# Tail reordering: warm-up matmuls between PE phases, earlier bias matmuls, fused attention combine, moved hidden bank

A Trainium2 kernel in raw Bass, reviewed for correctness before it was run.

## The reference

~~~python
import numpy as np
import jax
import jax.numpy as jnp
def _softmax(x, axis=-1):
    return jax.nn.softmax(x, axis=axis)
def _gelu(x):
    return jax.nn.gelu(x, approximate=True)
def _silu(x):
    return jax.nn.silu(x)
def _sigmoid(x):
    return jax.nn.sigmoid(x)
def _layernorm(x, axis=-1, eps=1e-05):
    m = jnp.mean(x, axis=axis, keepdims=True)
    v = jnp.var(x, axis=axis, keepdims=True)
    return (x - m) / jnp.sqrt(v + eps)
def _scatter_add(tgt, idx, src, axis=0):
    return tgt.at[idx].add(src)
def _segment_sum(src, seg, n):
    return jax.ops.segment_sum(src, seg, n)
kernel_name = 'mk_metaformer_d1_conv_nchw128_r4_97de3a'
def setup_inputs(seed: int=0):
    np.random.seed(seed)
    _w = jnp.asarray
    def _rec_inputs():
        import jax
        import jax.numpy as jnp
        _gk = jax.random.key(seed)
        x = -0.0002928 + 1 * jax.random.normal(jax.random.fold_in(_gk, 1), (8, 32, 16, 16), jnp.float32)
        return x
    x = _rec_inputs()
    def _L0_conv_setup():
        import jax, jax.numpy as jnp
        import numpy as np
        B, C, H, W = (8, 32, 16, 16)
        def _conv1x1(t, w, b):
            return jnp.einsum('bchw,oc->bohw', t, w) + b[None, :, None, None]
        key = jax.random.key(seed)
        ks = jax.random.split(key, 6)
        s = 1.0 / np.sqrt(C)
        return {'x': jax.random.normal(ks[0], (B, C, H, W), dtype=jnp.float32), 'freq_weights': jnp.ones((C,), dtype=jnp.float32), 'wq': jax.random.normal(ks[1], (C, C), dtype=jnp.float32) * s, 'bq': jnp.zeros((C,), dtype=jnp.float32), 'wk': jax.random.normal(ks[2], (C, C), dtype=jnp.float32) * s, 'bk': jnp.zeros((C,), dtype=jnp.float32), 'wv': jax.random.normal(ks[3], (C, C), dtype=jnp.float32) * s, 'bv': jnp.zeros((C,), dtype=jnp.float32), 'wo': jax.random.normal(ks[4], (C, C), dtype=jnp.float32) * s, 'bo': jnp.zeros((C,), dtype=jnp.float32)}
    _L0_conv_all = _L0_conv_setup()
    _L0_conv_in = {k: v for k, v in _L0_conv_all.items() if k in ('freq_weights', 'wq', 'bq', 'wk', 'bk', 'wv', 'bv', 'wo', 'bo')}
    del _L0_conv_all
    def _L0_ffn_setup():
        import jax, jax.numpy as jnp
        import numpy as np
        B, S, D, E, H, O, K = (128, 512, 32, 16, 128, 32, 8)
        key = jax.random.key(seed)
        k0, k1, k2, k3 = jax.random.split(key, 4)
        x = jax.random.normal(k0, (B, S, D), dtype=jnp.float32)
        gate_w = jax.random.normal(k1, (E, D), dtype=jnp.float32) * (1.0 / np.sqrt(D))
        gate_b = jnp.zeros((E,), dtype=jnp.float32)
        weight1 = jax.random.uniform(k2, (E, D + 1, H), dtype=jnp.float32, minval=-1.0, maxval=1.0) * (1.0 / np.sqrt(D + 1))
        weight2 = jax.random.uniform(k3, (E, H + 1, O), dtype=jnp.float32, minval=-1.0, maxval=1.0) * (1.0 / np.sqrt(H + 1))
        return {'x': x, 'gate_w': gate_w, 'gate_b': gate_b, 'weight1': weight1, 'weight2': weight2}
    _L0_ffn_all = _L0_ffn_setup()
    _L0_ffn_in = {k: v for k, v in _L0_ffn_all.items() if k in ('gate_w', 'gate_b', 'weight1', 'weight2')}
    del _L0_ffn_all
    return {'x': x, 'L0_conv_freq_weights': _L0_conv_in['freq_weights'], 'L0_conv_wq': _L0_conv_in['wq'], 'L0_conv_bq': _L0_conv_in['bq'], 'L0_conv_wk': _L0_conv_in['wk'], 'L0_conv_bk': _L0_conv_in['bk'], 'L0_conv_wv': _L0_conv_in['wv'], 'L0_conv_bv': _L0_conv_in['bv'], 'L0_conv_wo': _L0_conv_in['wo'], 'L0_conv_bo': _L0_conv_in['bo'], 'L0_ffn_gate_w': _L0_ffn_in['gate_w'], 'L0_ffn_gate_b': _L0_ffn_in['gate_b'], 'L0_ffn_weight1': _L0_ffn_in['weight1'], 'L0_ffn_weight2': _L0_ffn_in['weight2']}
def reference(x, L0_conv_freq_weights, L0_conv_wq, L0_conv_bq, L0_conv_wk, L0_conv_bk, L0_conv_wv, L0_conv_bv, L0_conv_wo, L0_conv_bo, L0_ffn_gate_w, L0_ffn_gate_b, L0_ffn_weight1, L0_ffn_weight2):
    import jax
    import jax.numpy as jnp
    def _L0_conv_ref(x, freq_weights, wq, bq, wk, bk, wv, bv, wo, bo):
        import jax, jax.numpy as jnp
        import numpy as np
        B, C, H, W = (8, 32, 16, 16)
        def _conv1x1(t, w, b):
            return jnp.einsum('bchw,oc->bohw', t, w) + b[None, :, None, None]
        b, c, h, w = x.shape
        n = h * w
        fd = jnp.fft.fft2(x, axes=(-2, -1))
        mag = jnp.abs(fd)
        freq_attn = mag * freq_weights[None, :, None, None]
        refined_freq = freq_attn * jnp.exp(1j * jnp.angle(fd))
        refined = jnp.fft.ifft2(refined_freq, axes=(-2, -1)).real.astype(x.dtype)
        q = _conv1x1(refined, wq, bq).reshape(b, c, n)
        k = _conv1x1(refined, wk, bk).reshape(b, c, n)
        v = _conv1x1(refined, wv, bv).reshape(b, c, n)
        scores = jnp.einsum('bcn,bcm->bnm', q, k) / jnp.sqrt(jnp.asarray(c, x.dtype))
        attn = jax.nn.softmax(scores, axis=-1)
        out = jnp.einsum('bnm,bcm->bcn', attn, v).reshape(b, c, h, w)
        return _conv1x1(out, wo, bo)
    def _L0_ffn_ref(x, gate_w, gate_b, weight1, weight2):
        import jax, jax.numpy as jnp
        import numpy as np
        B, S, D, E, H, O, K = (128, 512, 32, 16, 128, 32, 8)
        Bn, Sn, Dn = x.shape
        logits = jnp.einsum('bsd,ed->bse', x, gate_w) + gate_b
        probs = jax.nn.softmax(logits, axis=1)
        vals, idx = jax.lax.top_k(probs.transpose(0, 2, 1), K)
        topv = vals.transpose(0, 2, 1)
        topi = idx.transpose(0, 2, 1)
        flat_idx = topi.reshape(Bn, K * E)
        gathered = jnp.take_along_axis(x, flat_idx[:, :, None], axis=1)
        gathered = gathered.reshape(Bn, K, E, Dn)
        pooled = jnp.einsum('bked,bke->bed', gathered, topv)
        ones = jnp.ones((E, Bn, 1), dtype=x.dtype)
        h = jnp.concatenate([pooled.transpose(1, 0, 2), ones], axis=-1)
        h = jax.nn.gelu(jnp.einsum('ebd,edh->ebh', h, weight1), approximate=False)
        h = jnp.concatenate([h, ones], axis=-1)
        out = jnp.einsum('ebh,eho->ebo', h, weight2)
        out = out.transpose(1, 0, 2)
        weighted = jnp.einsum('beo,bke->bkeo', out, topv).reshape(Bn, K * E, O)
        outputs = jnp.zeros((Bn, Sn, O), dtype=x.dtype)
        outputs = outputs.at[jnp.arange(Bn)[:, None], flat_idx].add(weighted)
        return outputs
    def _gn(v, G=32, eps=1e-05):
        B_, C_, H_, W_ = v.shape
        g = v.reshape(B_, G, C_ // G, H_, W_)
        m = jnp.mean(g, axis=(2, 3, 4), keepdims=True)
        s = jnp.var(g, axis=(2, 3, 4), keepdims=True)
        return ((g - m) / jnp.sqrt(s + eps)).reshape(v.shape)
    def _ln_c(v, eps=1e-06):
        m = jnp.mean(v, axis=1, keepdims=True)
        s = jnp.var(v, axis=1, keepdims=True)
        return (v - m) / jnp.sqrt(s + eps)
    def _ln_t(v, eps=1e-05):
        m = jnp.mean(v, axis=-1, keepdims=True)
        s = jnp.var(v, axis=-1, keepdims=True)
        return (v - m) / jnp.sqrt(s + eps)
    def _to_tokens(v):
        B_, C_, H_, W_ = v.shape
        return v.reshape(B_, C_, H_ * W_).transpose(0, 2, 1)
    def _from_tokens(t, like):
        B_, C_, H_, W_ = like.shape
        return t.transpose(0, 2, 1).reshape(B_, C_, H_, W_)
    x = x + _L0_conv_ref(_ln_c(x), L0_conv_freq_weights, L0_conv_wq, L0_conv_bq, L0_conv_wk, L0_conv_bk, L0_conv_wv, L0_conv_bv, L0_conv_wo, L0_conv_bo)
    t = _to_tokens(x)
    t = t + _L0_ffn_ref(_ln_t(t), L0_ffn_gate_w, L0_ffn_gate_b, L0_ffn_weight1, L0_ffn_weight2)
    x = _from_tokens(t, x)
    return x
_drawn_inputs = setup_inputs
def setup_inputs(seed=0):
    import zlib
    import numpy as np
    out = dict(_drawn_inputs(seed))
    spreads = {'L0_conv_freq_weights': (1.0, 0.2),
     'L0_conv_bq': (0.0, 0.1),
     'L0_conv_bk': (0.0, 0.8),
     'L0_conv_bv': (0.0, 0.1),
     'L0_conv_bo': (0.0, 0.1),
     'L0_ffn_gate_b': (0.0, 0.1)}
    factors = {'L0_ffn_gate_w': 8.0, 'L0_ffn_weight1': 8.0, 'L0_ffn_weight2': 8.0}
    for name, (base, spread) in spreads.items():
        noise = np.random.default_rng([zlib.crc32(name.encode()), seed]).standard_normal(out[name].shape)
        drawn = base * np.exp(spread * noise) if base else spread * noise
        out[name] = jnp.asarray(drawn.astype(out[name].dtype))
    for name, factor in factors.items():
        out[name] = (out[name] * factor).astype(out[name].dtype)
    return out
~~~

## The kernel before

This version passed the check below.

~~~python
from contextlib import ExitStack
import numpy as np
import concourse.bass as bass
from concourse import mybir
B, C, H, W = 8, 32, 16, 16
N = H * W
GROUPS = 2
B4 = B // GROUPS
P = B4 * C
HALF = N // 2
E, K, HID = 16, 8, 128
E4 = P // C
J = E // E4
START_WARM = 6
LOOP_WARM = 0
LN_C_EPS, LN_T_EPS = 1e-6, 1e-5
SCALE = float(C) ** -0.5
P_SCALE = 4096.0
PARTS = 3
NOT_A_LOGIT = float(np.finfo(np.float32).min)
F32 = mybir.dt.float32
BF16 = mybir.dt.bfloat16
F16 = mybir.dt.float16
ALU = mybir.AluOpType
ACT = mybir.ActivationFunctionType
AX = mybir.AxisListType
NORM_COLS = {"center": P, "average": P, "freq": 1, "bq": 1, "bk": 1, "bv": 1, "bo": 1}
PROJ_COLS = {"wq": P, "wk": P, "wv": P, "wo": P, "ident": P}
GATE_COLS = {"gate": GROUPS * P, "gate_b": P, "own_batch": P, "stack": P, "own_slot": P, "own_rows": GROUPS * P}
FFN_COLS = {"w1": J * HID, "w2": E * C, "b1": HID, "expert_of": P, "row_expert": P, "b2": C, "tiled_ident": GROUPS * P}
def columns(cols):
    at, out = 0, {}
    for name, width in cols.items():
        out[name] = slice(at, at + width)
        at += width
    return out, at
def build(nc, x, norm_pack, proj_pack, gate_pack, ffn_pack, out):
    with ExitStack() as ctx:
        def sb(name, shape, dtype=F32):
            return ctx.enter_context(nc.sbuf_tensor(name, shape, dtype))
        def sem(name):
            return ctx.enter_context(nc.semaphore(name))
        def unpack(name, cols):
            where, width = columns(cols)
            tile = sb(name, [P, width])
            return tile, {k: tile[:, s] for k, s in where.items()}
        norm_tile, nw = unpack("norm_tile", NORM_COLS)
        proj_tile, pw = unpack("proj_tile", PROJ_COLS)
        gate_tile, gw = unpack("gate_tile", GATE_COLS)
        ffn_tile, fw = unpack("ffn_tile", FFN_COLS)
        ident = pw["ident"]
        x_sb = sb("x_sb", [P, GROUPS, N])
        eps = sb("eps", [P, 2])
        sq = sb("sq", [P, GROUPS, N])
        log_var = sb("log_var", [P, GROUPS, N])
        rstd = sb("rstd", [P, GROUPS, N])
        y = sb("y", [P, GROUPS, N])
        q = sb("q", [P, GROUPS, N])
        k = sb("k", [P, GROUPS, N])
        wvo = sb("wvo", [P, P])
        bias_out = sb("bias_out", [P, 1])
        x_bias = sb("x_bias", [P, GROUPS, N])
        v = sb("v", [P, GROUPS, 2, B4, C])
        v_rest = sb("v_rest", [P, GROUPS, 2, B4, C])
        v_parts = sb("v_parts", [P, GROUPS, 2, B4, PARTS, C], BF16)
        neg_max = sb("neg_max", [P, B, 2])
        row_sum = sb("row_sum", [P, B, 2])
        row_rcp = sb("row_rcp", [P, B, 2])
        expd = sb("expd", [P, 3, 2, N])
        p_hi = sb("p_hi", [P, 2, 2, N], F16)
        p_lo = sb("p_lo", [P, 2, 2, N], F16)
        attn_sum = sb("attn_sum", [P, GROUPS, 2, B4, C])
        attn = sb("attn", [P, GROUPS, 2, B4, C])
        t = sb("t", [P, GROUPS, N])
        tn = sb("tn", [P, GROUPS, N])
        tn_tok = sb("tn_tok", [P, GROUPS, 2, P])
        ones_row = sb("ones_row", [1, N])
        top = sb("top", [P, K])
        neg_top = sb("neg_top", [P, 1])
        marked = sb("marked", [P, N])
        chosen = sb("chosen", [P, N])
        gexp = sb("gexp", [P, N])
        gsum = sb("gsum", [P, 1])
        grcp = sb("grcp", [P, 1])
        gprob = sb("gprob", [P, N])
        gprobT = sb("gprobT", [P, 2, P])
        pooled = sb("pooled", [P, P])
        pooled_bd = sb("pooled_bd", [P, J, B, E4])
        hidden = sb("hidden", [P, J, B, E4])
        ffn_out = sb("ffn_out", [P, B, J, E4])
        ffn_bd = sb("ffn_bd", [P, GROUPS * P])
        result = sb("result", [P, GROUPS, N])
        warm = sb("warm", [P, 1], BF16)
        bank = [ctx.enter_context(nc.psum_tensor(f"bank{i}", [P, 512], F32)) for i in range(8)]
        xc_ps = [bank[6][:, 0:N], bank[7][:, 0:N]]
        var_ps = [bank[4][:, 0:N], bank[5][:, 0:N]]
        q_ps = [bank[6][:, 0:N], bank[7][:, 0:N]]
        k_ps = [bank[4][:, 0:N], bank[5][:, 0:N]]
        wvo_ps = bank[3][:, 0:P]
        bias_ps = bank[3][:, P:P + 1]
        v_ps = [bank[2][:, 0:2 * P], bank[5][:, 0:2 * P]]
        score_ps = [bank[i][:, :].rearrange("p (h m) -> p h m", h=2) for i in range(B4)]
        turn_ps = [bank[4 + i][:, :].rearrange("p (h n) -> p h n", h=2) for i in range(2)]
        attn_ps = [bank[6 + i][:, 0:4 * PARTS * C].rearrange("p (b h s) -> p b h s", b=2, h=2) for i in range(2)]
        back_ps = [bank[0][:, 0:N], bank[2][:, 0:N]]
        xc2_ps = [bank[1][:, 0:N], bank[3][:, 0:N]]
        var2_ps = [bank[0][:, 0:N], bank[2][:, 0:N]]
        logit_ps = bank[4][:, 0:N]
        tok_ps = bank[0][:, :].rearrange("p (g h c) -> p g h c", g=GROUPS, h=2)
        gpT_ps = bank[5][:, 0:2 * P].rearrange("p (h r) -> p h r", h=2)
        pool_ps = bank[2][:, 0:P]
        stack_ps = bank[3][:, 0:P].rearrange("p (b j e) -> p j b e", b=B, j=J)
        hid_ps = bank[4][:, 0:P]
        eo_ps = bank[5][:, 0:P]
        tiled_ps = bank[6][:, 0:GROUPS * P]
        scat_ps = [bank[0][:, 0:N], bank[1][:, 0:N]]
        warm_ps = bank[7]
        x_in = [sem(f"x_in{g}") for g in range(GROUPS)]
        norm_in, proj_in, gate_in, ffn_in = sem("norm_in"), sem("proj_in"), sem("gate_in"), sem("ffn_in")
        ready = sem("ready")
        xc_done, sq_done, var_done = sem("xc_done"), sem("sq_done"), sem("var_done")
        log_done, rstd_done, y_done = sem("log_done"), sem("rstd_done"), sem("y_done")
        wvo_done, wvo_copied = sem("wvo_done"), sem("wvo_copied")
        qp_done, kp_done, vp_done = sem("qp_done"), sem("kp_done"), sem("vp_done")
        q_done, k_done, v_done = sem("q_done"), sem("k_done"), sem("v_done")
        score_done, max_done, exp_done = sem("score_done"), sem("max_done"), sem("exp_done")
        rcp_done, bias_done = sem("rcp_done"), sem("bias_done")
        turn_done, hi_done, lo_done, attn_done = sem("turn_done"), sem("hi_done"), sem("lo_done"), sem("attn_done")
        split_step, split_done, x_bias_done = sem("split_step"), sem("split_done"), sem("x_bias_done")
        summed, scaled, back_done = sem("summed"), sem("scaled"), sem("back_done")
        t_done, xc2_done, sq2_done, var2_done = sem("t_done"), sem("xc2_done"), sem("sq2_done"), sem("var2_done")
        log2_done, rstd2_done, tn_done = sem("log2_done"), sem("rstd2_done"), sem("tn_done")
        logit_done, top_done, neg_done = sem("logit_done"), sem("top_done"), sem("neg_done")
        mark_done, chosen_done, gexp_done = sem("mark_done"), sem("chosen_done"), sem("gexp_done")
        grcp_done, gprob_done = sem("grcp_done"), sem("gprob_done")
        tok_done, tok_copied, gpT_done, gpT_copied = sem("tok_done"), sem("tok_copied"), sem("gpT_done"), sem("gpT_copied")
        pool_done, pool_copied, stack_done, stack_copied = sem("pool_done"), sem("pool_copied"), sem("stack_done"), sem("stack_copied")
        hid_done, gelu_done, eo_done, eo_copied = sem("hid_done"), sem("gelu_done"), sem("eo_done"), sem("eo_copied")
        tiled_done, tiled_copied, scat_done = sem("tiled_done"), sem("tiled_copied"), sem("scat_done")
        result_done, stored = sem("result_done"), sem("stored")
        x_cm = x.rearrange("(g b) c h w -> g (b c) (h w)", g=GROUPS)
        out_cm = out.rearrange("(g b) c h w -> g (b c) (h w)", g=GROUPS)
        block = ctx.enter_context(nc.Block())
        @block.sync
        def _(sp):
            sp.dma_start(x_sb[:, 0, :], x_cm[0]).then_inc(x_in[0], 16)
            sp.dma_start(x_sb[:, 1, :], x_cm[1]).then_inc(x_in[1], 16)
            sp.dma_start(proj_tile[:, :], proj_pack).then_inc(proj_in, 16)
            sp.dma_start(gate_tile[:, :], gate_pack).then_inc(gate_in, 16)
            sp.dma_start(ffn_tile[:, :], ffn_pack).then_inc(ffn_in, 16)
            sp.wait_ge(result_done, 1)
            sp.dma_start(out_cm[0], result[:, 0, :]).then_inc(stored, 16)
            sp.wait_ge(stored, 16 * GROUPS)
        @block.gpsimd
        def _(pool):
            def step(ins, n):
                ins.then_inc(split_step, 1)
                pool.wait_ge(split_step, n)
            pool.wait_ge(bias_done, 1)
            pool.wait_ge(x_in[0], 16)
            pool.wait_ge(x_in[1], 16)
            for g in range(GROUPS):
                pool.wait_ge(v_done, g + 1)
                part = [v_parts[:, g, :, :, s, :] for s in range(PARTS)]
                step(nc.gpsimd.tensor_tensor(v_rest[:, g], v[:, g], part[0], ALU.subtract), 2 * g + 1)
                step(nc.gpsimd.tensor_copy(part[1], v_rest[:, g]), 2 * g + 2)
                nc.gpsimd.tensor_tensor(part[2], v_rest[:, g], part[1], ALU.subtract).then_inc(split_done, 1)
            nc.gpsimd.tensor_scalar(x_bias[:, :, :], x_sb[:, :, :], bias_out[:, :], 1.0, ALU.add,
                                    ALU.mult).then_inc(x_bias_done, 1)
        @block.scalar
        def _(act):
            act.dma_start(norm_tile[:, :], norm_pack).then_inc(norm_in, 16)
            nc.scalar.preload_act_table_set("natural_log_exp_and_others")
            act.wait_ge(ready, 3)
            for g in range(GROUPS):
                act.wait_ge(xc_done, g + 1)
                nc.scalar.activation(sq[:, g, :], xc_ps[g], ACT.Square).then_inc(sq_done, 1)
            for g in range(GROUPS):
                act.wait_ge(var_done, g + 1)
                nc.scalar.activation(log_var[:, g, :], var_ps[g], ACT.Ln, bias=eps[:, 0:1]).then_inc(log_done, 1)
                act.wait_ge(log_done, g + 1)
                nc.scalar.activation(rstd[:, g, :], log_var[:, g, :], ACT.Exp, scale=-0.5).then_inc(rstd_done, 1)
            for g in range(GROUPS):
                act.wait_ge(kp_done, g + 1)
                nc.scalar.activation(k[:, g, :], k_ps[g], ACT.Identity, bias=nw["bk"]).then_inc(k_done, 1)
            for g in range(GROUPS):
                act.wait_ge(vp_done, g + 1)
                nc.scalar.copy(v_parts[:, g, :, :, 0, :], v_ps[g].rearrange("p (h b c) -> p h b c", h=2, b=B4))
                nc.scalar.copy(v[:, g].rearrange("p h b c -> p (h b c)"), v_ps[g]).then_inc(v_done, 1)
            def exponentials(b):
                act.wait_ge(max_done, b + 1)
                if b >= 3:
                    act.wait_ge(turn_done, b - 2)
                for h in range(2):
                    nc.scalar.activation(expd[:, b % 3, h, :], score_ps[b % B4][:, h, :], ACT.Exp,
                                         bias=neg_max[:, b, h:h + 1],
                                         accum_out=row_sum[:, b, h:h + 1]).then_inc(exp_done, 1)
            def high_part(b):
                act.wait_ge(turn_done, b + 1)
                if b >= 2:
                    act.wait_ge(attn_done, b - 1)
                nc.scalar.activation(p_hi[:, b % 2], turn_ps[b % 2], ACT.Identity,
                                     scale=P_SCALE).then_inc(hi_done, 1)
            def square(g):
                act.wait_ge(xc2_done, g + 1)
                nc.scalar.activation(sq[:, g, :], xc2_ps[g], ACT.Square).then_inc(sq2_done, 1)
            def inverse_deviation(g):
                act.wait_ge(var2_done, g + 1)
                nc.scalar.activation(log_var[:, g, :], var2_ps[g], ACT.Ln, bias=eps[:, 1:2]).then_inc(log2_done, 1)
                act.wait_ge(log2_done, g + 1)
                nc.scalar.activation(rstd[:, g, :], log_var[:, g, :], ACT.Exp, scale=-0.5).then_inc(rstd2_done, 1)
            for b in range(B + 1):
                if b < B:
                    exponentials(b)
                if b >= 1:
                    high_part(b - 1)
                if b == B - 1:
                    square(0)
            inverse_deviation(0)
            square(1)
            inverse_deviation(1)
            act.wait_ge(neg_done, 1)
            act.wait_ge(mark_done, 1)
            nc.scalar.activation(gexp[:, :], logit_ps, ACT.Exp, bias=neg_top[:, :],
                                 accum_out=gsum[:, :]).then_inc(gexp_done, 1)
            act.wait_ge(tok_done, 1)
            nc.scalar.copy(tn_tok[:, :, :, :], tok_ps).then_inc(tok_copied, 1)
            nc.scalar.preload_act_table(ACT.Gelu)
            act.wait_ge(hid_done, 1)
            nc.scalar.activation(hidden[:, :, :, :].rearrange("p j b e -> p (j b e)"), hid_ps,
                                 ACT.Gelu).then_inc(gelu_done, 1)
            act.wait_ge(result_done, 2)
            act.dma_start(out_cm[1], result[:, 1, :]).then_inc(stored, 16)
        @block.vector
        def _(dve):
            nc.vector.memset(warm[:, :], 0.0).then_inc(ready, 1)
            nc.vector.memset(eps[:, 0:1], LN_C_EPS).then_inc(ready, 1)
            nc.vector.memset(eps[:, 1:2], LN_T_EPS).then_inc(ready, 1)
            nc.vector.memset(ones_row[:, :], 1.0).then_inc(ready, 1)
            dve.wait_ge(wvo_done, 1)
            nc.vector.tensor_copy(wvo[:, :], wvo_ps).then_inc(wvo_copied, 1)
            dve.wait_ge(norm_in, 16)
            nc.vector.tensor_scalar(bias_out[:, :], bias_ps, nw["bo"], None, ALU.add).then_inc(bias_done, 1)
            for g in range(GROUPS):
                dve.wait_ge(rstd_done, g + 1)
                nc.vector.scalar_tensor_tensor(y[:, g, :], xc_ps[g], nw["freq"], rstd[:, g, :],
                                               ALU.mult, ALU.mult).then_inc(y_done, 1)
            for g in range(GROUPS):
                dve.wait_ge(qp_done, g + 1)
                nc.vector.tensor_scalar(q[:, g, :], q_ps[g], nw["bq"], SCALE, ALU.add,
                                        ALU.mult).then_inc(q_done, 1)
            def row_maxima(b):
                dve.wait_ge(score_done, b + 1)
                nc.vector.tensor_reduce(neg_max[:, b, :], score_ps[b % B4], AX.X, ALU.max,
                                        negate=True).then_inc(max_done, 1)
            def low_part(b):
                dve.wait_ge(hi_done, b + 1)
                nc.vector.scalar_tensor_tensor(p_lo[:, b % 2].rearrange("p m n -> p (m n)"),
                                               turn_ps[b % 2].rearrange("p m n -> p (m n)"), P_SCALE,
                                               p_hi[:, b % 2].rearrange("p m n -> p (m n)"),
                                               ALU.mult, ALU.subtract).then_inc(lo_done, 1)
            def combine(pair):
                g, bs = 2 * pair // B4, slice(2 * pair % B4, 2 * pair % B4 + 2)
                batches = slice(2 * pair, 2 * pair + 2)
                dve.wait_ge(exp_done, 4 * (pair + 1))
                nc.vector.reciprocal(row_rcp[:, batches, :], row_sum[:, batches, :]).then_inc(rcp_done, 1)
                dve.wait_ge(attn_done, 2 * (pair + 1))
                for b in range(2):
                    ins = nc.vector.tensor_reduce(attn_sum[:, g, :, bs.start + b, :],
                                                  attn_ps[pair % 2][:, b].rearrange("p h (s c) -> p h c s", s=PARTS),
                                                  AX.X, ALU.add)
                ins.then_inc(summed, 1)
                dve.wait_ge(summed, pair + 1)
                dve.wait_ge(rcp_done, pair + 1)
                for b in range(2):
                    ins = nc.vector.tensor_tensor(
                        attn[:, g, :, bs.start + b, :], attn_sum[:, g, :, bs.start + b, :],
                        row_rcp[:, 2 * pair + b, :].unsqueeze(2).to_broadcast([P, 2, C]), ALU.mult)
                ins.then_inc(scaled, 1)
            def add_residual(g):
                dve.wait_ge(back_done, g + 1)
                dve.wait_ge(x_bias_done, 1)
                nc.vector.scalar_tensor_tensor(t[:, g, :], back_ps[g], 1.0 / P_SCALE, x_bias[:, g, :],
                                               ALU.mult, ALU.add).then_inc(t_done, 1)
            def normalise(g):
                dve.wait_ge(rstd2_done, g + 1)
                nc.vector.tensor_tensor(tn[:, g, :], xc2_ps[g], rstd[:, g, :], ALU.mult).then_inc(tn_done, 1)
            row_maxima(0)
            row_maxima(1)
            for b in range(B):
                if b + 2 < B:
                    row_maxima(b + 2)
                low_part(b)
                if b in (2, 4):
                    combine(b // 2 - 1)
                if b == 5:
                    add_residual(0)
                if b == 6:
                    combine(2)
            normalise(0)
            combine(3)
            add_residual(1)
            normalise(1)
            dve.wait_ge(logit_done, 1)
            nc.vector.max(top[:, :], logit_ps).then_inc(top_done, 1)
            dve.wait_ge(top_done, 1)
            nc.vector.tensor_scalar(neg_top[:, :], top[:, 0:1], -1.0, None, ALU.mult).then_inc(neg_done, 1)
            nc.vector.match_replace(marked[:, :], top[:, :], logit_ps, NOT_A_LOGIT).then_inc(mark_done, 1)
            dve.wait_ge(mark_done, 1)
            nc.vector.tensor_scalar(chosen[:, :], marked[:, :], NOT_A_LOGIT, None,
                                    ALU.is_equal).then_inc(chosen_done, 1)
            dve.wait_ge(gexp_done, 1)
            nc.vector.reciprocal(grcp[:, :], gsum[:, :]).then_inc(grcp_done, 1)
            dve.wait_ge(chosen_done, 1)
            dve.wait_ge(grcp_done, 1)
            nc.vector.scalar_tensor_tensor(gprob[:, :], gexp[:, :], grcp[:, :], chosen[:, :],
                                           ALU.mult, ALU.mult).then_inc(gprob_done, 1)
            dve.wait_ge(gpT_done, 1)
            nc.vector.tensor_copy(gprobT[:, :, :], gpT_ps).then_inc(gpT_copied, 1)
            dve.wait_ge(pool_done, 1)
            nc.vector.tensor_tensor(pooled[:, :], pool_ps, gw["own_batch"], ALU.mult).then_inc(pool_copied, 1)
            dve.wait_ge(stack_done, 1)
            nc.vector.tensor_tensor(pooled_bd[:, :, :, :], stack_ps,
                                    gw["own_slot"].rearrange("p (j b e) -> p j b e", j=J, b=B),
                                    ALU.mult).then_inc(stack_copied, 1)
            dve.wait_ge(eo_done, 1)
            nc.vector.tensor_tensor(ffn_out[:, :, :, :].rearrange("p b j e -> p j b e"),
                                    eo_ps.rearrange("p (j b e) -> p j b e", j=J, b=B),
                                    gw["own_slot"].rearrange("p (j b e) -> p j b e", j=J, b=B),
                                    ALU.mult).then_inc(eo_copied, 1)
            dve.wait_ge(tiled_done, 1)
            nc.vector.tensor_tensor(ffn_bd[:, :], tiled_ps, gw["own_rows"], ALU.mult).then_inc(tiled_copied, 1)
            for g in range(GROUPS):
                dve.wait_ge(scat_done, g + 1)
                nc.vector.tensor_tensor(result[:, g, :], scat_ps[g], t[:, g, :], ALU.add).then_inc(result_done, 1)
        @block.tensor
        def _(pe):
            mm = nc.tensor.matmul
            def keep_warm(n):
                for _ in range(n):
                    mm(warm_ps[:, :], warm[:, :].to_broadcast([P, P]), warm[:, :].to_broadcast([P, 512]),
                       start=True, stop=True)
            pe.wait_ge(ready, 1)
            keep_warm(START_WARM)
            pe.wait_ge(norm_in, 16)
            for g in range(GROUPS):
                pe.wait_ge(x_in[g], 16)
                mm(xc_ps[g], nw["center"], x_sb[:, g, :], start=True, stop=True).then_inc(xc_done, 1)
            pe.wait_ge(proj_in, 16)
            mm(bias_ps, pw["wo"], nw["bv"], start=True, stop=True)
            mm(wvo_ps, pw["wv"], pw["wo"], start=True, stop=True).then_inc(wvo_done, 1)
            for g in range(GROUPS):
                pe.wait_ge(sq_done, g + 1)
                mm(var_ps[g], nw["average"], sq[:, g, :], start=True, stop=True).then_inc(var_done, 1)
            for g in range(GROUPS):
                pe.wait_ge(y_done, g + 1)
                mm(q_ps[g], pw["wq"], y[:, g, :], start=True, stop=True).then_inc(qp_done, 1)
                mm(k_ps[g], pw["wk"], y[:, g, :], start=True, stop=True).then_inc(kp_done, 1)
            def values(g):
                pe.wait_ge(wvo_copied, 1)
                if g == 1:
                    pe.wait_ge(k_done, 2)
                for h in range(2):
                    last = mm(v_ps[g][:, h * P:(h + 1) * P], y[:, g, h * HALF:(h + 1) * HALF], wvo[:, :],
                              start=True, stop=True)
                last.then_inc(vp_done, 1)
            def scores(pair):
                g = 2 * pair // B4
                pe.wait_ge(q_done, g + 1)
                pe.wait_ge(k_done, g + 1)
                if pair == 1:
                    pe.wait_ge(v_done, 1)
                    pe.wait_ge(bias_done, 1)
                for h in range(2):
                    for b in (2 * pair, 2 * pair + 1):
                        b4 = b % B4
                        if g and h == 0:
                            pe.wait_ge(exp_done, 2 * (b4 + 1))
                        rows = slice(C * b4, C * (b4 + 1))
                        s = mm(score_ps[b4][:, h, :], q[rows, g, h * HALF:(h + 1) * HALF], k[rows, g, :],
                               start=True, stop=True)
                        if h == 1:
                            s.then_inc(score_done, 1)
            def turn(b):
                pe.wait_ge(exp_done, 2 * (b + 1))
                if b == 1:
                    pe.wait_ge(v_done, 2)
                if b >= 2:
                    pe.wait_ge(lo_done, b - 1)
                for h in range(2):
                    for m in range(2):
                        last = nc.tensor.transpose(turn_ps[b % 2][:, m, h * HALF:(h + 1) * HALF],
                                                   expd[:, b % 3, h, m * HALF:(m + 1) * HALF], ident)
                last.then_inc(turn_done, 1)
            def attend(b):
                g, b4, pair = b // B4, b % B4, b // 2
                if b % B4 == 0:
                    pe.wait_ge(split_done, g + 1)
                if b % 2 == 0 and pair >= 2:
                    pe.wait_ge(summed, pair - 1)
                pe.wait_ge(lo_done, b + 1)
                for h in range(2):
                    terms = [(part, m) for m in range(2) for part in (p_hi, p_lo)]
                    for i, (part, m) in enumerate(terms):
                        last = mm(attn_ps[pair % 2][:, b % 2, h, :],
                                  part[:, b % 2, m, h * HALF:(h + 1) * HALF],
                                  v_parts[:, g, m, b4].rearrange("p s c -> p (s c)"),
                                  start=(i == 0), stop=(i == len(terms) - 1))
                last.then_inc(attn_done, 1)
            def turn_back(g):
                pe.wait_ge(scaled, 2 * (g + 1))
                pe.wait_ge(exp_done, 2 * B4 + 2 * (1 if g == 0 else 3))
                for h in range(2):
                    last = nc.tensor.transpose(back_ps[g][:, h * HALF:(h + 1) * HALF],
                                               attn[:, g, h].rearrange("p b c -> p (b c)"), ident)
                last.then_inc(back_done, 1)
            def centre(g):
                pe.wait_ge(t_done, g + 1)
                pe.wait_ge(exp_done, 2 * B4 + 2 * (2 if g == 0 else 4))
                mm(xc2_ps[g], nw["center"], t[:, g, :], start=True, stop=True).then_inc(xc2_done, 1)
            def variance(g):
                pe.wait_ge(sq2_done, g + 1)
                mm(var2_ps[g], nw["average"], sq[:, g, :], start=True, stop=True).then_inc(var2_done, 1)
            scores(0)
            values(0)
            values(1)
            scores(1)
            for b in range(B):
                turn(b)
                if b in (1, 3):
                    scores(b // 2 + 2)
                if b == 5:
                    turn_back(0)
                if b == 6:
                    centre(0)
                keep_warm(LOOP_WARM)
                if b >= 1:
                    attend(b - 1)
            attend(B - 1)
            variance(0)
            turn_back(1)
            centre(1)
            variance(1)
            pe.wait_ge(gate_in, 16)
            pe.wait_ge(ready, 4)
            pe.wait_ge(lo_done, B)
            mm(logit_ps, gw["gate_b"][0:1, :], ones_row[:, :], start=True, stop=False)
            for g in range(GROUPS):
                pe.wait_ge(tn_done, g + 1)
                last = mm(logit_ps, gw["gate"][:, g * P:(g + 1) * P], tn[:, g, :],
                          start=False, stop=(g == GROUPS - 1))
            last.then_inc(logit_done, 1)
            for g in range(GROUPS):
                for h in range(2):
                    last = nc.tensor.transpose(tok_ps[:, g, h, :], tn[:, g, h * HALF:(h + 1) * HALF], ident)
            last.then_inc(tok_done, 1)
            pe.wait_ge(gprob_done, 1)
            for h in range(2):
                last = nc.tensor.transpose(gpT_ps[:, h, :], gprob[:, h * HALF:(h + 1) * HALF], ident)
            last.then_inc(gpT_done, 1)
            pe.wait_ge(gpT_copied, 1)
            pe.wait_ge(tok_copied, 1)
            for g in range(GROUPS):
                rows = slice(g * B4 * E, (g + 1) * B4 * E)
                for h in range(2):
                    last = mm(pool_ps[:, rows], tn_tok[:, g, h, :], gprobT[:, h, rows],
                              start=(h == 0), stop=(h == 1))
            last.then_inc(pool_done, 1)
            pe.wait_ge(pool_copied, 1)
            mm(bank[3][:, 0:P], gw["stack"], pooled[:, :], start=True, stop=True).then_inc(stack_done, 1)
            pe.wait_ge(ffn_in, 16)
            mm(hid_ps, fw["b1"][0:E, :], fw["expert_of"][0:E, :], start=True, stop=False, skip_group_check=True)
            mm(tiled_ps, fw["row_expert"][0:E, :], fw["b2"][0:E, :].unsqueeze(1).to_broadcast([E, B, C]),
               start=True, stop=False)
            pe.wait_ge(stack_copied, 1)
            for j in range(J):
                last = mm(hid_ps[:, j * B * E4:(j + 1) * B * E4], fw["w1"][:, j * HID:(j + 1) * HID],
                          pooled_bd[:, j, :, :].rearrange("p b e -> p (b e)"),
                          start=False, stop=(j == J - 1), skip_group_check=True)
            last.then_inc(hid_done, 1)
            pe.wait_ge(gelu_done, 1)
            for j in range(J):
                cols = slice(j * B * E4, (j + 1) * B * E4)
                last = mm(eo_ps[:, cols], fw["w2"][:, j * P:(j + 1) * P],
                          hidden[:, j, :, :].rearrange("p b e -> p (b e)"), start=True, stop=True)
            last.then_inc(eo_done, 1)
            pe.wait_ge(eo_copied, 1)
            mm(tiled_ps, ffn_out[:, :, :, :].rearrange("p b j e -> p (b j e)"), fw["tiled_ident"],
               start=False, stop=True).then_inc(tiled_done, 1)
            pe.wait_ge(tiled_copied, 1)
            for g in range(GROUPS):
                mm(scat_ps[g], ffn_bd[:, g * P:(g + 1) * P], gprob[:, :],
                   start=True, stop=True).then_inc(scat_done, 1)
def block_diagonal(w):
    r, c = w.shape
    d = np.zeros((B4, r, B4, c), w.dtype)
    for b4 in range(B4):
        d[b4, :, b4, :] = w
    return d.reshape(B4 * r, B4 * c)
def packed(cols, parts):
    where, width = columns(cols)
    a = np.zeros((P, width), np.float32)
    for name, part in parts.items():
        a[0:part.shape[0], where[name]] = part
    return a
def kernel(x, L0_conv_freq_weights, L0_conv_wq, L0_conv_bq, L0_conv_wk, L0_conv_bk, L0_conv_wv, L0_conv_bv,
           L0_conv_wo, L0_conv_bo, L0_ffn_gate_w, L0_ffn_gate_b, L0_ffn_weight1, L0_ffn_weight2):
    import concourse.bacc as bacc
    from concourse.bass_utils import run_bass_kernel_spmd
    f = lambda a: np.asarray(a)
    eye = np.eye(C, dtype=np.float32)
    average = block_diagonal(np.full((C, C), 1.0 / C, np.float32))
    per_channel = lambda a: np.tile(f(a), B4).reshape(P, 1)
    row = np.arange(P)
    gate = np.zeros((P, GROUPS, GROUPS, B4 * E), np.float32)
    for g in range(GROUPS):
        gate[:, g, g, :] = block_diagonal(f(L0_ffn_gate_w).T)
    slot = np.zeros((E4, C, J, B, E4), np.float32)
    for e4 in range(E4):
        slot[e4, :, :, :, e4] = 1.0
    expert = np.zeros((J, E4, J, B, E4), np.float32)
    for e in range(E):
        expert[e // E4, e % E4, e // E4, :, e % E4] = 1.0
    w1, w2 = f(L0_ffn_weight1), f(L0_ffn_weight2)
    arrays = {
        "x": np.ascontiguousarray(f(x)),
        "norm_pack": packed(NORM_COLS, {
            "center": np.eye(P, dtype=np.float32) - average, "average": average,
            "freq": per_channel(L0_conv_freq_weights), "bq": per_channel(L0_conv_bq),
            "bk": per_channel(L0_conv_bk), "bv": per_channel(L0_conv_bv), "bo": per_channel(L0_conv_bo)}),
        "proj_pack": packed(PROJ_COLS, {
            "wq": block_diagonal(f(L0_conv_wq).T), "wk": block_diagonal(f(L0_conv_wk).T),
            "wv": block_diagonal(f(L0_conv_wv)), "wo": block_diagonal(f(L0_conv_wo).T),
            "ident": np.eye(P, dtype=np.float32)}),
        "gate_pack": packed(GATE_COLS, {
            "gate": gate.reshape(P, GROUPS * P), "gate_b": np.tile(f(L0_ffn_gate_b), B).reshape(1, P),
            "own_batch": (row[:, None] // C == (row[None, :] // E) % B4).astype(np.float32),
            "stack": np.tile(eye, (B4, B4)),
            "own_slot": slot.reshape(P, P),
            "own_rows": (row[:, None] // E == np.arange(GROUPS * P)[None, :] // C).astype(np.float32)}),
        "ffn_pack": packed(FFN_COLS, {
            "w1": w1[:, 0:C, :].reshape(J, E4, C, HID).transpose(1, 2, 0, 3).reshape(P, J * HID),
            "w2": w2[:, 0:HID, :].transpose(1, 0, 2).reshape(HID, E * C),
            "b1": w1[:, C, :], "expert_of": expert.reshape(E, P),
            "row_expert": np.tile(np.eye(E, dtype=np.float32), (1, B)),
            "b2": w2[:, HID, :], "tiled_ident": np.tile(eye, (E4, B))}),
    }
    nc = bacc.Bacc("TRN2", target_bir_lowering=False, num_devices=1)
    args = [nc.dram_tensor(n, a.shape, F32, kind="ExternalInput").ap() for n, a in arrays.items()]
    out = nc.dram_tensor("out", (B, C, H, W), F32, kind="ExternalOutput").ap()
    build(nc, *args, out)
    r = run_bass_kernel_spmd(nc, [arrays], core_ids=[0])
    return r.results[0]["out"]
~~~

## The change

The change shortens the latency-bound stretches of the kernel. Dummy matmuls (`keep_warm`) fill PE waits before the query/key projection and throughout the tail, so that the PE clock does not drop back. The variance matmuls no longer wait for the projection weights, and the gate and expert bias matmuls are issued early, with `hid_ps` moved to bank 1. Each pair's two reductions and two scalings in `combine` become one instruction each over a small shared `attn_sum`, and `normalise(0)` moves behind `add_residual(1)`.

~~~diff
--- before.py
+++ after.py
@@ -12,8 +12,9 @@
 E4 = P // C
 J = E // E4
 START_WARM = 6
 LOOP_WARM = 0
+TAIL_WARM = (1, 2, 1, 2, 5, 1, 1, 1, 1, 1, 1)
 LN_C_EPS, LN_T_EPS = 1e-6, 1e-5
 SCALE = float(C) ** -0.5
 P_SCALE = 4096.0
 PARTS = 3
@@ -68,9 +69,9 @@
         row_rcp = sb("row_rcp", [P, B, 2])
         expd = sb("expd", [P, 3, 2, N])
         p_hi = sb("p_hi", [P, 2, 2, N], F16)
         p_lo = sb("p_lo", [P, 2, 2, N], F16)
-        attn_sum = sb("attn_sum", [P, GROUPS, 2, B4, C])
+        attn_sum = sb("attn_sum", [P, 2, 2, C])
         attn = sb("attn", [P, GROUPS, 2, B4, C])
         t = sb("t", [P, GROUPS, N])
         tn = sb("tn", [P, GROUPS, N])
         tn_tok = sb("tn_tok", [P, GROUPS, 2, P])
@@ -109,9 +110,9 @@
         tok_ps = bank[0][:, :].rearrange("p (g h c) -> p g h c", g=GROUPS, h=2)
         gpT_ps = bank[5][:, 0:2 * P].rearrange("p (h r) -> p h r", h=2)
         pool_ps = bank[2][:, 0:P]
         stack_ps = bank[3][:, 0:P].rearrange("p (b j e) -> p j b e", b=B, j=J)
-        hid_ps = bank[4][:, 0:P]
+        hid_ps = bank[1][:, 0:P]
         eo_ps = bank[5][:, 0:P]
         tiled_ps = bank[6][:, 0:GROUPS * P]
         scat_ps = [bank[0][:, 0:N], bank[1][:, 0:N]]
         warm_ps = bank[7]
@@ -264,20 +265,16 @@
                 batches = slice(2 * pair, 2 * pair + 2)
                 dve.wait_ge(exp_done, 4 * (pair + 1))
                 nc.vector.reciprocal(row_rcp[:, batches, :], row_sum[:, batches, :]).then_inc(rcp_done, 1)
                 dve.wait_ge(attn_done, 2 * (pair + 1))
-                for b in range(2):
-                    ins = nc.vector.tensor_reduce(attn_sum[:, g, :, bs.start + b, :],
-                                                  attn_ps[pair % 2][:, b].rearrange("p h (s c) -> p h c s", s=PARTS),
-                                                  AX.X, ALU.add)
-                ins.then_inc(summed, 1)
+                nc.vector.tensor_reduce(attn_sum[:, :, :, :].rearrange("p b h c -> p (b h) c"),
+                                        attn_ps[pair % 2].rearrange("p b h (s c) -> p (b h) c s", s=PARTS),
+                                        AX.X, ALU.add).then_inc(summed, 1)
                 dve.wait_ge(summed, pair + 1)
                 dve.wait_ge(rcp_done, pair + 1)
-                for b in range(2):
-                    ins = nc.vector.tensor_tensor(
-                        attn[:, g, :, bs.start + b, :], attn_sum[:, g, :, bs.start + b, :],
-                        row_rcp[:, 2 * pair + b, :].unsqueeze(2).to_broadcast([P, 2, C]), ALU.mult)
-                ins.then_inc(scaled, 1)
+                nc.vector.tensor_tensor(attn[:, g, :, bs, :].rearrange("p h b c -> p b h c"), attn_sum[:, :, :, :],
+                                        row_rcp[:, batches, :].unsqueeze(3).to_broadcast([P, 2, 2, C]),
+                                        ALU.mult).then_inc(scaled, 1)
             def add_residual(g):
                 dve.wait_ge(back_done, g + 1)
                 dve.wait_ge(x_bias_done, 1)
                 nc.vector.scalar_tensor_tensor(t[:, g, :], back_ps[g], 1.0 / P_SCALE, x_bias[:, g, :],
@@ -296,11 +293,11 @@
                 if b == 5:
                     add_residual(0)
                 if b == 6:
                     combine(2)
-            normalise(0)
             combine(3)
             add_residual(1)
+            normalise(0)
             normalise(1)
             dve.wait_ge(logit_done, 1)
             nc.vector.max(top[:, :], logit_ps).then_inc(top_done, 1)
             dve.wait_ge(top_done, 1)
@@ -345,14 +342,15 @@
             pe.wait_ge(norm_in, 16)
             for g in range(GROUPS):
                 pe.wait_ge(x_in[g], 16)
                 mm(xc_ps[g], nw["center"], x_sb[:, g, :], start=True, stop=True).then_inc(xc_done, 1)
+            for g in range(GROUPS):
+                pe.wait_ge(sq_done, g + 1)
+                mm(var_ps[g], nw["average"], sq[:, g, :], start=True, stop=True).then_inc(var_done, 1)
             pe.wait_ge(proj_in, 16)
             mm(bias_ps, pw["wo"], nw["bv"], start=True, stop=True)
             mm(wvo_ps, pw["wv"], pw["wo"], start=True, stop=True).then_inc(wvo_done, 1)
-            for g in range(GROUPS):
-                pe.wait_ge(sq_done, g + 1)
-                mm(var_ps[g], nw["average"], sq[:, g, :], start=True, stop=True).then_inc(var_done, 1)
+            keep_warm(1)
             for g in range(GROUPS):
                 pe.wait_ge(y_done, g + 1)
                 mm(q_ps[g], pw["wq"], y[:, g, :], start=True, stop=True).then_inc(qp_done, 1)
                 mm(k_ps[g], pw["wk"], y[:, g, :], start=True, stop=True).then_inc(kp_done, 1)
@@ -435,59 +433,70 @@
                     centre(0)
                 keep_warm(LOOP_WARM)
                 if b >= 1:
                     attend(b - 1)
+            keep_warm(TAIL_WARM[0])
             attend(B - 1)
             variance(0)
-            turn_back(1)
-            centre(1)
-            variance(1)
             pe.wait_ge(gate_in, 16)
+            pe.wait_ge(ffn_in, 16)
             pe.wait_ge(ready, 4)
             pe.wait_ge(lo_done, B)
+            pe.wait_ge(summed, B4 - 1)
             mm(logit_ps, gw["gate_b"][0:1, :], ones_row[:, :], start=True, stop=False)
-            for g in range(GROUPS):
-                pe.wait_ge(tn_done, g + 1)
-                last = mm(logit_ps, gw["gate"][:, g * P:(g + 1) * P], tn[:, g, :],
-                          start=False, stop=(g == GROUPS - 1))
-            last.then_inc(logit_done, 1)
+            mm(tiled_ps, fw["row_expert"][0:E, :], fw["b2"][0:E, :].unsqueeze(1).to_broadcast([E, B, C]),
+               start=True, stop=False)
+            turn_back(1)
+            keep_warm(TAIL_WARM[1])
+            centre(1)
+            pe.wait_ge(tn_done, 1)
+            mm(logit_ps, gw["gate"][:, 0:P], tn[:, 0, :], start=False, stop=False)
+            keep_warm(TAIL_WARM[2])
+            variance(1)
+            keep_warm(TAIL_WARM[3])
+            pe.wait_ge(tn_done, 2)
+            mm(logit_ps, gw["gate"][:, P:2 * P], tn[:, 1, :], start=False, stop=True).then_inc(logit_done, 1)
             for g in range(GROUPS):
                 for h in range(2):
                     last = nc.tensor.transpose(tok_ps[:, g, h, :], tn[:, g, h * HALF:(h + 1) * HALF], ident)
             last.then_inc(tok_done, 1)
+            mm(hid_ps, fw["b1"][0:E, :], fw["expert_of"][0:E, :], start=True, stop=False, skip_group_check=True)
+            keep_warm(TAIL_WARM[4])
             pe.wait_ge(gprob_done, 1)
             for h in range(2):
                 last = nc.tensor.transpose(gpT_ps[:, h, :], gprob[:, h * HALF:(h + 1) * HALF], ident)
             last.then_inc(gpT_done, 1)
+            keep_warm(TAIL_WARM[5])
             pe.wait_ge(gpT_copied, 1)
             pe.wait_ge(tok_copied, 1)
             for g in range(GROUPS):
                 rows = slice(g * B4 * E, (g + 1) * B4 * E)
                 for h in range(2):
                     last = mm(pool_ps[:, rows], tn_tok[:, g, h, :], gprobT[:, h, rows],
                               start=(h == 0), stop=(h == 1))
             last.then_inc(pool_done, 1)
+            keep_warm(TAIL_WARM[6])
             pe.wait_ge(pool_copied, 1)
             mm(bank[3][:, 0:P], gw["stack"], pooled[:, :], start=True, stop=True).then_inc(stack_done, 1)
-            pe.wait_ge(ffn_in, 16)
-            mm(hid_ps, fw["b1"][0:E, :], fw["expert_of"][0:E, :], start=True, stop=False, skip_group_check=True)
-            mm(tiled_ps, fw["row_expert"][0:E, :], fw["b2"][0:E, :].unsqueeze(1).to_broadcast([E, B, C]),
-               start=True, stop=False)
+            keep_warm(TAIL_WARM[7])
             pe.wait_ge(stack_copied, 1)
             for j in range(J):
                 last = mm(hid_ps[:, j * B * E4:(j + 1) * B * E4], fw["w1"][:, j * HID:(j + 1) * HID],
                           pooled_bd[:, j, :, :].rearrange("p b e -> p (b e)"),
                           start=False, stop=(j == J - 1), skip_group_check=True)
             last.then_inc(hid_done, 1)
+            keep_warm(TAIL_WARM[8])
             pe.wait_ge(gelu_done, 1)
             for j in range(J):
                 cols = slice(j * B * E4, (j + 1) * B * E4)
                 last = mm(eo_ps[:, cols], fw["w2"][:, j * P:(j + 1) * P],
                           hidden[:, j, :, :].rearrange("p b e -> p (b e)"), start=True, stop=True)
             last.then_inc(eo_done, 1)
+            keep_warm(TAIL_WARM[9])
             pe.wait_ge(eo_copied, 1)
             mm(tiled_ps, ffn_out[:, :, :, :].rearrange("p b j e -> p (b j e)"), fw["tiled_ident"],
                start=False, stop=True).then_inc(tiled_done, 1)
+            keep_warm(TAIL_WARM[10])
             pe.wait_ge(tiled_copied, 1)
             for g in range(GROUPS):
                 mm(scat_ps[g], ffn_bd[:, g * P:(g + 1) * P], gprob[:, :],
                    start=True, stop=True).then_inc(scat_done, 1)
~~~

## The check

The check is the build for the chip, then a run in the instruction-level simulator with its race detector on. The run must end, and the outputs must be finite and agree with the reference within bounds. The ways it can end:

A. it passes
B. a data race: two accesses to the same memory (SBUF, PSUM or DRAM) that nothing orders, a PSUM bank conflict among them
C. a semaphore race: a wait that different increments can meet, or an increment or clear that is not ordered with a wait and can change what the wait sees
D. deadlock or hang: instructions wait on each other for ever, whether the build finds the cycle, the simulator stops, or the run times out
E. NaN or inf turns up in an output or on the way
F. wrong values: finite, but they differ from the reference by more than the check allows
G. a read of memory that was never written or still holds another tile's data, or an access out of bounds
H. the build refuses the kernel: no space, an operand or instruction that the hardware rules do not allow, or a check of the builder such as low-precision accumulation
I. the chip stops the program with an error

## The review, before the run

**Greatest risk: the bank the dummy matmuls write.** `keep_warm` writes `warm_ps[:, :]`, and `warm_ps = bank[7]`, so every call overwrites all 512 columns with zeros under `start=True`. Bank 7 also holds `xc_ps[1]`, `q_ps[1]` and `attn_ps[1]`. In the old version the only non-empty call was `keep_warm(START_WARM)`, before anything lived there. Each new call needs bank 7 to be dead.

*`keep_warm(1)` after the `wvo_ps` matmul.*
- `xc_ps[1]` has two readers. The ScalarE `Square` is covered by `pe.wait_ge(sq_done, g + 1)`.
- The second reader is VectorE: `scalar_tensor_tensor(y[:, g, :], xc_ps[g], nw["freq"], rstd[:, g, :], ...)`, behind `rstd_done` 2.
- PE waits on `y_done` only after the dummy matmul.
- VectorE's knowledge of PE reaches at most `var_done` 2 (through ScalarE) and `wvo_done` 1. Both are incremented by matmuls issued before the dummy one, which increments nothing.
- So the PE write and the VectorE read of bank 7, columns 0:256, are unordered.
- In likely timing, PE needs only three short matmuls after `var_ps[1]`, while ScalarE still has Ln and Exp to run. The zeros land first, `y[:, 1, :]` becomes zero, and batches 4 to 7 lose their attention input.

*`keep_warm(TAIL_WARM[0])` before `attend(B - 1)`.*
- The loop's last trip ran `attend(6)`: pair 3, `attn_ps[1][:, 0]`, bank 7 columns 0:192.
- Its only reader is `combine(3)`, behind `attn_done` 8, which `attend(7)` supplies after the dummy matmul.
- This is PE after PE, so it is ordered, but batch 6's product is erased. Alone this would give wrong values, later in the run.

*The other `TAIL_WARM` calls* follow `turn_back(1)`, which waits `scaled` 4. `combine(3)` has read bank 7 by then, so they are safe.

**Other banks.**
- Bank 4, early `logit_ps`: `lo_done` 8 covers the last readers of `turn_ps`. Safe.
- Bank 6, early `tiled_ps`: `pe.wait_ge(summed, B4 - 1)` means `summed` 3, so `combine(2)` has read `attn_ps[0]`. No later start touches bank 6. Safe.
- Bank 1, `hid_ps`: issued after `tn_done` 2, so `normalise(0)` has read `xc2_ps[0]`. `scat_ps[1]` comes after `gelu_done`. Safe.
- Bank 2: `variance(1)` follows `centre(1)`, which waited `t_done` 2. Safe.
- Banks 0 and 5: `tok_copied` and `gpT_copied` are still waited on. Safe.

**Fused combine.**
- `attn_ps` viewed as `(b h) c s` is [P, 4, 32, 3] with strides 96, 1, 32. The output `(b h) c` matches.
- `row_rcp[:, batches, :]` is ordered b, h, as is `attn_sum`; the `attn` output view is also b, h, c. Three free dimensions were already used by the `pooled_bd` multiply.
- One `attn_sum` for all pairs is VectorE only, with `summed` between write and read. The next pair's overwrite follows the previous multiply in queue order and behind a later `lo_done` to `attn_done` round trip.

**Counts and deadlock.**
- `summed` and `scaled` still gain one per pair, reaching 4.
- PE's wait on `tn_done` 1 follows `centre(1)`. VectorE runs `add_residual(1)`, then `normalise(0)`, which needs `rstd2_done` 1 from the earlier `variance(0)`. No cycle.
- Moving the variance matmuls ahead of `proj_in` creates none either.

**Initialisation.** `ready` 1 covers `warm`; `ffn_in` and `gate_in` are waited on before use. No unwritten read is visible.

**Least trust:** `keep_warm(1)` before the `y_done` waits. The race detector should object when VectorE reads bank 7 for group 1. A detector that looked only at overlap in time would leave finite wrong values instead.

A 2%, B 83%, C 1%, D 1%, E 1%, F 10%, G 1%, H 1%, I 0%

Forecast: B.

## The result

The version failed with a data race.

~~~text
PsumBankConflict: PSUM bank conflict (core 0): DVE READ(bank7) and the earlier PE WRITE(bank7) both use PSUM bank 7, partitions 0-31, and nothing orders them: the earlier instruction is PE instruction #13 and engine DVE is only synchronized with PE instructions through #12. Two engines may not access one 2048-byte PSUM bank within the same 32-partition quadrant at the same time, reads included and whether or not their bytes overlap (here partitions 0-127 on PE and 0-127 on DVE): the bank is one single-ported RAM per partition and the hardware does not arbitrate. On trn2 the NEFF runs to completion and NRT reports TRAINIUM_NC_ERROR_TYPE_PSUM_COLLISION (NRT_EXEC_COMPLETED_WITH_ERR, code 1004), a colliding read can return corrupted data and a colliding Activation or DVE write is mostly dropped; measured for every pairing of a PE write, an Activation read or write and a DVE read or write in one block, clean across quadrants and across banks. Order the two with a semaphore wait, or put them on different banks. (neuron-cc's scheduler fences such pairs, in a pass concourse does not run; Tile serializes the accesses to each PSUM bank.)
Prior Instruction I-313 :  PE Matmult out=[dt.float32@bank7_set:[[512, 128], [1, 512]]] in=[dt.bfloat16@warm_set:[[1, 128], [0, 512]], dt.bfloat16@warm_set:[[1, 128], [0, 128]]] start_tensor_calc=True stop_tensor_calc=True tile_size=(128, 128) tile_position=(0, 0) 
Current Instruction I-191 : DVE TensorScalarPtr wait:S[rstd_done]>=2 out=[dt.float32@y_set+256:[[512, 128], [1, 256]]] in=[dt.float32@bank7_set:[[512, 128], [1, 256]], dt.float32@norm_tile_set+256:[[261, 128], [1, 1]], dt.float32@rstd_set+256:[[512, 128], [1, 256]]] op0=AluOpType.mult reverse0=False op1=AluOpType.mult reverse1=False apply_transpose=False is_tensor_scalar_addr=False is_scalar_tensor_tensor=True is_tensor_tensor_scan=False negate_second_output=False  update:S[y_done]++1
~~~

## The repair

A later version passed the same check. Against the failing version:

~~~diff
--- before.py
+++ after.py
@@ -115,7 +115,6 @@
         eo_ps = bank[5][:, 0:P]
         tiled_ps = bank[6][:, 0:GROUPS * P]
         scat_ps = [bank[0][:, 0:N], bank[1][:, 0:N]]
-        warm_ps = bank[7]
         x_in = [sem(f"x_in{g}") for g in range(GROUPS)]
         norm_in, proj_in, gate_in, ffn_in = sem("norm_in"), sem("proj_in"), sem("gate_in"), sem("ffn_in")
         ready = sem("ready")
@@ -333,9 +332,9 @@
         @block.tensor
         def _(pe):
             mm = nc.tensor.matmul
-            def keep_warm(n):
+            def keep_warm(n, spare=bank[7]):
                 for _ in range(n):
-                    mm(warm_ps[:, :], warm[:, :].to_broadcast([P, P]), warm[:, :].to_broadcast([P, 512]),
+                    mm(spare[:, :], warm[:, :].to_broadcast([P, P]), warm[:, :].to_broadcast([P, 512]),
                        start=True, stop=True)
             pe.wait_ge(ready, 1)
             keep_warm(START_WARM)
@@ -349,7 +348,7 @@
             pe.wait_ge(proj_in, 16)
             mm(bias_ps, pw["wo"], nw["bv"], start=True, stop=True)
             mm(wvo_ps, pw["wv"], pw["wo"], start=True, stop=True).then_inc(wvo_done, 1)
-            keep_warm(1)
+            keep_warm(1, bank[0])
             for g in range(GROUPS):
                 pe.wait_ge(y_done, g + 1)
                 mm(q_ps[g], pw["wq"], y[:, g, :], start=True, stop=True).then_inc(qp_done, 1)
@@ -431,10 +430,10 @@
                     turn_back(0)
                 if b == 6:
                     centre(0)
-                keep_warm(LOOP_WARM)
                 if b >= 1:
                     attend(b - 1)
-            keep_warm(TAIL_WARM[0])
+            pe.wait_ge(exp_done, 2 * B)
+            keep_warm(TAIL_WARM[0], bank[3])
             attend(B - 1)
             variance(0)
             pe.wait_ge(gate_in, 16)
~~~

## Which parts matter

Each of these was run through the same check:

- only the part of the repair at lines 336 to 338 (from `def keep_warm(n):`) of the failing version: failed with a data race, as before
- the repair without its part at lines 118 to 118 (from `warm_ps = bank[7]`) of the failing version: passed the check
- the repair without its part at lines 352 to 352 (from `keep_warm(1)`) of the failing version: failed with a data race, as before
- the repair without its part at lines 434 to 437 (from `keep_warm(LOOP_WARM)`) of the failing version: gave wrong values ("output 0 (8, 32, 16, 16): relative error 2.199e-01 (under 2e-2 is asked for); farthest at (6, 11, 15, 3): 2.203787326812744 for -22.176231384277344")

## Why

**The fault.** The change puts `keep_warm(1)` between the `wvo_ps` matmul and the `y_done` waits. At that point `keep_warm` writes `warm_ps[:, :]`, and `warm_ps = bank[7]`. Bank 7 also holds `xc_ps[1]`, which is still wanted.

`xc_ps[1]` has two readers. ScalarE squares it, and PE has waited for each square through `sq_done` before its variance matmul. VectorE reads it later in `scalar_tensor_tensor(y[:, g, :], xc_ps[g], ...)`. PE first learns of that read from `pe.wait_ge(y_done, g + 1)`, which comes after the dummy matmul.

**How the message arises.** The matmuls on PE count out as follows:
- `START_WARM` gives 6.
- The two centring matmuls make 8.
- The two variance matmuls make 10.
- The bias matmul is the 11th and the `wvo_ps` matmul the 12th.
- The new dummy matmul is the 13th.

VectorE has waited on `wvo_done`, which the 12th increments. Its wait on `rstd_done` reaches PE through `var_done` at the latest, which is older. The dummy matmul increments nothing. So VectorE is synchronized through #12 and the write is #13, as the tool says. The current instruction waits for `rstd_done` 2 and writes `y_set+256`, which is the trip with g = 1.

**A second fault behind it.** `keep_warm(TAIL_WARM[0])` stands between the loop, whose last trip runs `attend(6)`, and `attend(B - 1)`. Batch 6 lies in `attn_ps[1][:, 0]`, bank 7 columns 0:192. `combine(3)` reads it only after `attn_done` 8, which `attend(7)` completes. The dummy matmul therefore zeroes batch 6's product in PE's own order. This is not a race, and the race detector does not report it. The check stopped on the first fault before the values could show it.

**The repair, part by part.**
- Lines 336 to 338 give `keep_warm` a bank argument that defaults to `bank[7]`. Alone they still race, because every call keeps its target. They make the changes of bank at line 352 and at lines 434 to 437 possible.
- Line 352 moves the first call to bank 0. Without it the race returns as before. This is a cure: `scores(0)` has not yet written bank 0, nothing has read it, and the live data in bank 7 stays untouched.
- Lines 434 to 437 move the second call to bank 3. Without them the run gives relative error 2.199e-01, farthest at index (6, 11, 15, 3). That is batch 6, as predicted above. Bank 3 held batch 7's scores, whose readers are finished once `exp_done` reaches 16, and `centre(1)` later restarts the bank.
- Within that part, `pe.wait_ge(exp_done, 2 * B)` repeats the wait that `turn(7)` has already made on PE, and `keep_warm(LOOP_WARM)` emitted nothing, since `LOOP_WARM` is 0. By the code, only the change of bank matters there; these lines were not run apart.
- Line 118 deletes a name that is no longer used. The repair passes without that deletion.

The fused `combine`, the new home of `hid_ps` and the new order of the tail's real matmuls are unchanged in the version that passes, so they did not cause the failure.

**Not settled.** No run shows what values the first fault alone would give. Nor is it shown whether the dummy write would land before, during or after VectorE's read on a chip.

## On a chip

Yes, on the code and the Trainium skill's PSUM page, which says that the hardware neither arbitrates nor stalls: an overlapping PE write and VectorE read of one bank and quadrant raises status 1004 and mostly returns wrong data, and a write that lands first, by the code, leaves zeros for `y[:, 1, :]`; whether either of these happens depends on timing that is not shown. The tail call would erase batch 6 on a chip as well, because it does so in PE's program order, but no chip run is shown.

## The review in hindsight

The review named the cause and the letter. The deciding step was to ask of each new `keep_warm` call whether bank 7 was dead there, and to list both readers of `xc_ps[1]` instead of stopping at the `Square` that `sq_done` covers. It then bounded VectorE's knowledge of PE at "`var_done` 2 (through ScalarE) and `wvo_done` 1", which is the tool's "through #12".

It also found the tail call, judged it "ordered, but batch 6's product is erased", and kept it apart from the race. The run without lines 434 to 437 bears this out, with the largest error in batch 6.

One step is weaker than it reads. "In likely timing, PE needs only three short matmuls" passes over `pe.wait_ge(proj_in, 16)`, which stands before those matmuls and may hold PE for a load. That wait holds VectorE too, through `dve.wait_ge(wvo_done, 1)`, so it does not settle whether the zeros land first on a chip. The forecast did not depend on it, since the order was missing either way.

## What to carry to other kernels

When a dummy or warm-up matmul is added, treat it as a full write of its bank: list every tile that shares the bank and find each reader's completion on the PE side before the call. A wait for one reader does not by itself cover a second reader on another engine. Look also for results in the bank that PE itself wrote and nobody has read yet, because PE's own order can make such an overwrite race-free and wrong when the reader waits for a matmul after the dummy one. After the first reported fault is fixed, check every other call of the same helper.
